# Graph network: sampled max-pooling layer, two graph-attention layers, one attention layer

A Trainium2 kernel in raw Bass, and a series of changes to it. Each change is traced through the code, then its result is given.

The kernel takes a batch of graphs through a maximum over sampled neighbours, two graph-attention layers and a masked attention layer, each followed by a normalisation. While the engines work on graph `b`, they already build the neighbour maximum of graph `b + 1`: the Tensor engine "picks" a neighbour slot by multiplying 0/1 matrices in `hot[0]` and `hot[1]` with the split features. For graphs after the first, `MADE_BY` says for each of 14 slots whether the Vector or the Scalar engine makes each chunk; for graph 0 the Vector engine makes all of them. After graph 0, a picked slot lands in the PSUM bank `spare`, or for the slots in `BESIDE` in `side[:, 512:1024]`, and `max_pick` folds it into `best_t`. Semaphores such as `hot_ready`, `hot_used` and `pick_maxed` order the engines against each other, and `settle()` drains the Vector engine against itself.

## The inputs

The reference program's inputs, by name, type and shape:

~~~text
x: float32 [8, 1024, 128]
adj: int32 [8, 1024, 1024]
L0_gnn_W: float32 [256, 128]
L0_gnn_b: float32 [128]
L1_gnn_W: float32 [128, 128]
L1_gnn_b: float32 [128]
L1_gnn_a: float32 [256]
L2_gnn_W: float32 [128, 128]
L2_gnn_a: float32 [256, 1]
L3_gnn_att_W: float32 [128, 128]
L3_gnn_W0: float32 [128, 128]
L3_gnn_b0: float32 [128]
L3_gnn_W1: float32 [128, 128]
L3_gnn_b1: float32 [128]
~~~

## The kernel

This version passes the check below. Parts that the changes do not touch are left out, as marked.

~~~python
import concourse.bass as bass
from concourse import mybir
from contextlib import ExitStack
F32 = mybir.dt.float32
BF16 = mybir.dt.bfloat16
F32R = mybir.dt.float32r
I32 = mybir.dt.int32
U32 = mybir.dt.uint32
ALU = mybir.AluOpType
ACT = mybir.ActivationFunctionType
AX = mybir.AxisListType
P = 128
SAMPLES = 25
NEG_SLOPE = 0.2
EPS = 1e-5
GROUP = 4
PARTS = 3
HALF = 4
RING = 3
LOWEST = -3.0e38
MASKED = 1000.0
GATHERED = (18, 18)
GATHERED_FIRST = 13
LATE = 6
PAUSE = 256
PAUSED = 1
PICKED = (SAMPLES - GATHERED[0], SAMPLES - GATHERED[1])
PICKS = PICKED[0] + PICKED[1]
MADE_BY = ("AA", "DA", "AA", "AA", "DD", "DA", "AA", "DD", "DA", "DD", "DD", "AA", "AA", "DD")
BESIDE = (1, 5, 6, 8, 13)
PICKED_FIRST = SAMPLES - GATHERED_FIRST
X_PARTS = 2
CHUNKS = 2
RSQRT_GUESS = float(0x5f3759df)
THIRD = 0.375 ** 0.5
class Signal:
    def __init__(self, ctx, nc, name, per, unit=1, ahead=0, first=None):
        self.sem = ctx.enter_context(nc.semaphore(name))
        self.per, self.unit, self.ahead = per, unit, ahead
        self.extra = 0 if first is None else first - per
    def at(self, b, k):
        extra = 0 if isinstance(b, int) and b == 0 else self.extra
        return b * (self.per * self.unit) + (k + self.ahead + extra) * self.unit
    def raised_by(self, instruction):
        return instruction.then_inc(self.sem, self.unit)
class Steps:
    def __init__(self, eng):
        self.settle = eng.drain
    def done(self, instruction):
        pass
    def link(self, instruction):
        self.settle()
FIRST_TILES = 12
FIRST_POOL = {3: 0, 7: 1, 10: 2, 12: 3, 14: 4, 17: 5, 20: 6, 23: 7}
FIRST_LISTS = 11
FIRST_FEEDS = {7: 0, 13: 1}
FEED_PLACE = {0: 0, 1: 1, 2: 2, 3: 7}
FEED = {0: (1, 2), 1: (1, 3), 2: (2, 0), 3: (2, 1)}
SIDE = {"layer 0": [("keys", 1, 1)],
# ... lines 60 to 73 left out
def gathered_slots(b, t):
    return GATHERED_FIRST if isinstance(b, int) and b == 0 else GATHERED[t // HALF]
def gathered_up_to(b, t):
    return sum(gathered_slots(b, i) for i in range(t % RING, t + 1, RING))
def chunks_made(engine, q, c=0):
    return sum(by.count(engine) for by in MADE_BY[:q]) + (MADE_BY[q][:c].count(engine) if c else 0)
def half_and_slot(b, q):
    if isinstance(b, int) and b == 0:
        return divmod(q, PICKED_FIRST)
    return (0, q) if q < PICKED[0] else (1, q - PICKED[0])
def wanted(b, q):
    h, slot = half_and_slot(b, q)
    return 2 * (gathered_slots(b, h * HALF) + slot) + 1
def late_rows(t):
    return LATE if t == 7 else 0
def tops(b):
    return -(-gathered_slots(b, 0) // 8) * 8
def ring_tiles(i, tiles):
    return len(range(i, tiles, RING))
def exists(b, ahead, graphs, in_loop):
    return in_loop or b + ahead < graphs
def build_graph_layers(nc, x, adj, w0, b0, w1, b1, a1, w2, a2, watt, w3a, b3a, w3b, b3b, out):
    B, N, C = x.shape
    T = N // P
    PAIRS = T // 2
    G = N // GROUP
    GP = P // GROUP
    LOOPED = B - 2
    TOP = tops(1)
# ... lines 103 to 107 left out
    with ExitStack() as ctx:
        def sb(name, shape, dt=F32):
            return ctx.enter_context(nc.sbuf_tensor(name, shape, dt))
        def ps(name, shape, dt=F32):
            return ctx.enter_context(nc.psum_tensor(name, shape, dt))
        def signal(name, per, unit=1, ahead=0, first=None):
            return Signal(ctx, nc, name, per, unit, ahead, first)
        ident = sb("ident", [P, P])
# ... lines 116 to 153 left out
        top_members = sb("top_members", [P, 2, TOP])
        missing = sb("missing", [P, 2, max(GATHERED)])
        row_base = sb("row_base", [P, 1])
        row_f = sb("row_f", [P, 2, max(GATHERED)])
        rows = sb("rows", [P, T, max(GATHERED)], U32)
        gathered = sb("gathered", [P, RING, max(GATHERED) * C])
        pause = sb("pause", [P, -(-max(GATHERED) // (4 * PAUSED)), PAUSE], BF16)
        running = sb("running", [P, T, N // 2], BF16)
        hot = [sb(f"hot{c}", [P, T // CHUNKS, N // 2], F32R) for c in range(CHUNKS)]
        x_parts = [sb(f"x_part{i}", [P, T, C], F32R) for i in range(X_PARTS)]
        best_t = sb("best_t", [P, N])
        pooled = sb("pooled", [P, T, C])
        xs = [sb(f"xs{i}", [P, T, C]) for i in range(2)]
        xt = sb("xt", [P, N])
        row_gain = sb("row_gain", [P, N])
        queries = row_gain
        work = sb("work", [P, 3, N])
        relu_part = work[:, 0, :].rearrange("p (t c) -> p t c", t=T)
        exp_part = work[:, 1, :].rearrange("p (t c) -> p t c", t=T)
# ... lines 173 to 215 left out
        def pick_bank(b, q):
            if isinstance(b, int) and b == 0:
                return big[:, 0:512] if q % 2 == 1 else spare[:, :]
            return side[:, 512:1024] if q in BESIDE else spare[:, :]
# ... lines 220 to 227 left out
        weights = ctx.enter_context(nc.semaphore("weights"))
        consts = ctx.enter_context(nc.semaphore("consts"))
        counting = ctx.enter_context(nc.semaphore("counting"))
        reps_ready = ctx.enter_context(nc.semaphore("reps_ready"))
        setup_psum = ctx.enter_context(nc.semaphore("setup_psum"))
        setup_done = ctx.enter_context(nc.semaphore("setup_done"))
# ... lines 234 to 250 left out
        gathers_begun = ctx.enter_context(nc.semaphore("gathers_begun"))
        loads_begun = ctx.enter_context(nc.semaphore("loads_begun"))
# ... lines 253 to 292 left out
        N_CONST = 11 + PICKED[0] + GROUP + HALF - 1
# ... lines 294 to 302 left out
        WEIGHTS_IN = 16 * len(loads)
        @block.sync
        def _(sp):
            def load_adj(b, t, freed=None, count=None):
                source = adj_tiles[b, t]
                if freed is not None:
                    sp.wait_ge(freed.sem, count)
                    sp.sem_inc(loads_begun, 1)
                adj_loaded[t % 2].raised_by(sp.dma_start(adj_in[:, t % 2, :], source))
            def turn(b, slot, t):
                sp.wait_ge(adj_converted.sem, adj_converted.at(b, t + 1))
                sp.sem_inc(loads_begun, 1)
                adj_t_ready[t % 2].raised_by(sp.dma_start_transpose(adj_t[slot][:, :, t * P:(t + 1) * P],
                                                                    adj_bf[:, t % 2, :]))
# ... lines 317 to 325 left out
            def load_next(b, t):
                load_adj(b, t, adj_converted, adj_converted.at(b, t - 1))
            def load_x(b, slot):
                if not (isinstance(b, int) and b < 2):
                    sp.wait_ge(out_stored.sem, out_stored.at(b - 1, 0))
                sp.dma_start(xs[slot][:, :, :], x_tiles[b]).then_inc(x_loaded[slot].sem, 16)
# ... lines 332 to 389 left out
        def _(pool):
# ... lines 391 to 403 left out
            for j in range(1, HALF):
                nc.gpsimd.tensor_copy(pack_w[:, j, j * GP:(j + 1) * GP], pack_w[:, 0, 0:GP]).then_inc(consts, 1)
            nc.gpsimd.memset(value_sum[:, C:C + 1], float(N)).then_inc(consts, 1)
            nc.gpsimd.memset(n_nodes[:, :], float(N)).then_inc(consts, 1)
            nc.gpsimd.memset(count_all[:, :], 2.0).then_inc(consts, 1)
            nc.gpsimd.memset(plus_one[:, :], 1.0).then_inc(consts, 1)
            for s in range(PICKED[0]):
                nc.gpsimd.memset(minus_count[:, s:s + 1], -float(wanted(1, s))).then_inc(consts, 1)
            steps = (count_through, 1), (count_rest, -1)
            for k, (table, step) in enumerate(steps):
# ... lines 414 to 448 left out
        def _(act):
            def convert(b, slot, pair, graph, place):
                for t in (2 * pair, 2 * pair + 1):
                    act.wait_ge(adj_loaded[t % 2].sem, adj_loaded[t % 2].at(graph, place + 1))
                    if not (isinstance(b, int) and b == 0 and t < 2):
                        act.wait_ge(adj_t_ready[t % 2].sem, adj_t_ready[t % 2].at(b, t // 2))
                    adj_converted.raised_by(nc.scalar.activation(
                        adj_bf[:, t % 2, :], adj_in[:, t % 2, :], ACT.Copy,
                        accum_out=degree[slot][:, t:t + 1]))
            def narrow(b, t, place):
                act.wait_ge(adj_loaded[t % 2].sem, adj_loaded[t % 2].at(b, place + t // 2 + 1))
                if t >= 2:
                    act.wait_ge(logits_psum.sem, logits_psum.at(b, t - 1))
                adj_narrowed.raised_by(nc.scalar.activation(
                    adj_less_1[:, t % 2, :], adj_in[:, t % 2, :], ACT.Identity, bias=minus_one[:, 0:1]))
            def take_count(b, h, j):
                act.wait_ge(count_psum.sem, count_psum.at(b, T * h + j + 1))
                if j == 0 and not (isinstance(b, int) and b == 0 and h == 0):
                    if h == 0 or isinstance(b, int) and b == 0:
                        act.wait_ge(hot_ready.sem, hot_ready.at(b, h * PICKED_FIRST * CHUNKS))
                        if not (isinstance(b, int) and b < 2):
                            act.wait_ge(hot_made.sem, hot_made.at(b, 0))
                    else:
                        act.wait_ge(hot_ready.sem, hot_ready.at(b, chunks_made("D", PICKED[0])))
                        act.wait_ge(hot_made.sem, hot_made.at(b, chunks_made("A", PICKED[0])))
                two_banks = h == 0 or isinstance(b, int) and b == 0
                bank = side[:, 0:512] if two_banks and j % 2 == 1 else spare[:, :]
                count_taken.raised_by(nc.scalar.copy(running[:, j, :], bank))
            def make_hot(b, q):
                h, s = half_and_slot(b, q)
                s += GATHERED[h] - GATHERED[0]
                per = T // CHUNKS
                for c in range(CHUNKS):
                    if MADE_BY[q][c] != "A":
                        continue
                    act.wait_ge(count_taken.sem, count_taken.at(b, T * h + per * (c + 1)))
                    act.wait_ge(hot_used.sem, hot_used.at(b, CHUNKS * (q - 1) + c + 1))
                    hot_apart.raised_by(nc.scalar.activation(
                        hot[c][:, :, :], running[:, per * c:per * (c + 1), :], ACT.Abs, bias=minus_count[:, s:s + 1]))
                    act.wait_ge(hot_apart.sem, hot_apart.at(b, chunks_made("A", q, c) + 1))
                    hot_made.raised_by(nc.scalar.activation(
                        hot[c][:, :, :], hot[c][:, :, :].bitcast(F32), ACT.Relu, scale=-1.0, bias=plus_one[:, 0:1]))
            def take_packed(b, pair):
                act.wait_ge(packed_ready.sem, packed_ready.at(b, pair + 1))
                if not (isinstance(b, int) and b == 1 and pair == 0):
                    act.wait_ge(packed_turned.sem, packed_turned.at(b, pair))
                packed_taken.raised_by(nc.scalar.copy(group_bits[:, :, :], packed[:, :, :]))
            def take_fed(b, layer, in_loop):
                ahead, pair = FEED[layer]
                if exists(b, ahead, B, in_loop):
                    take_packed(b + ahead, pair)
            def feed(b, slot, layer, in_loop):
                ahead, pair = FEED[layer]
                if exists(b, ahead, B, in_loop):
                    convert(b + ahead, (slot + ahead) % 2, pair, b, FEED_PLACE[layer])
            def take_xt(b, layer):
                if layer == 0 and not (isinstance(b, int) and b == 0):
                    act.wait_ge(x_normed.sem, x_normed.at(b, 0))
                for h in range(2):
                    act.wait_ge(x_turned.sem, x_turned.at(b, 2 * layer + h + 1))
                    xt_ready.raised_by(nc.scalar.activation(xt[:, halves[h]], low[:, halves[h]], ACT.Copy,
                                                            accum_out=x_sum[:, h:h + 1]))
            def norm_half(b, slot, layer):
                act.wait_ge(norm_scale.sem, norm_scale.at(b, layer + 1))
                for t in range(T // 2, T):
                    if layer == 3 and t == T - 1:
                        act.wait_ge(x_normed.sem, x_normed.at(b, 4))
                    last = nc.scalar.activation(xs[slot][:, t, :], xs[slot][:, t, :], ACT.Identity,
                                                scale=rstd[:, t:t + 1], bias=offset[:, t:t + 1])
                x_normed2.raised_by(last)
            def take_xw(b, step, src):
                for h in range(2):
                    tiles = slice(HALF * h, HALF * h + HALF)
                    act.wait_ge(xw_psum.sem, xw_psum.at(b, 2 * step + h + 1))
                    xw_ready.raised_by(nc.scalar.copy(values[:, tiles, 0:C], src[:, tiles, :]))
# ... lines 524 to 562 left out
            def graph(b, slot, in_loop):
# ... lines 564 to 567 left out
                if exists(b, 1, B, in_loop):
                    make_hot(b + 1, 0)
                take_fed(b, 0, in_loop)
                if exists(b, 1, B, in_loop):
                    make_hot(b + 1, 1)
                norm_half(b, slot, 0)
                gat(b, slot, 1, in_loop)
                gat(b, slot, 2, in_loop)
                take_xt(b, 3)
                act.wait_ge(q_psum.sem, q_psum.at(b, 1))
                q_ready.raised_by(nc.scalar.mul(queries[:, :], high, float(C) ** -0.5))
                place = 3 if exists(b, 2, B, in_loop) else 2 if exists(b, 1, B, in_loop) else -2
                for t in range(2):
                    narrow(b, t, place)
                take_xw(b, 0, low_t)
                for t in range(T + 2):
                    if t < T:
# ... lines 585 to 587 left out
                        att_exp.raised_by(nc.scalar.activation(work[:, t % 3, :], (low, high)[t % 2], ACT.Exp,
                                                               bias=neg_max[:, t:t + 1],
                                                               accum_out=row_sum[:, t:t + 1]))
                        if t + 2 < T:
                            narrow(b, t + 2, place)
# ... lines 593 to 595 left out
                if exists(b, 1, B, in_loop):
                    make_hot(b + 1, 11)
                for h in range(2):
                    act.wait_ge(att_heads.sem, att_heads.at(b, h + 1))
                    att_tanh.raised_by(nc.scalar.activation(xt[:, halves[h]], low[:, halves[h]], ACT.Tanh))
                take_xw(b, 1, high_t)
                feed(b, slot, 3, in_loop)
                if exists(b, 1, B, in_loop):
                    make_hot(b + 1, 12)
                act.wait_ge(att_tanh.sem, att_tanh.at(b, 2))
                act.wait_ge(xw_ready.sem, xw_ready.at(b, 4))
                for h in range(2):
                    tiles = slice(HALF * h, HALF * h + HALF)
                    act.wait_ge(att_heads.sem, att_heads.at(b, 2 + h + 1))
                    att_tanh.raised_by(nc.scalar.activation(head[:, tiles, :], low_t[:, tiles, :], ACT.Tanh))
                take_fed(b, 3, in_loop)
                if exists(b, 2, B, in_loop):
                    for j in range(T):
                        take_count(b + 2, 0, j)
                norm_half(b, slot, 3)
            def first_feed(b, pair):
                convert(b, b, pair, 0, b * T // 2 + pair - FIRST_TILES // 2)
            act.wait_ge(consts, N_CONST)
            att_tanh.raised_by(nc.scalar.mul(ident_masked[:, :], ident[:, :], MASKED))
            nc.scalar.copy(group_key[:, :], group_key_i).then_inc(setup_done, 1)
            for pair in range(3):
                first_feed(0, pair)
            act.wait_ge(setup_psum, 1)
            for l in range(2):
# ... lines 625 to 651 left out
        def _(pe):
# ... lines 653 to 675 left out
            def spare_counted(b, h):
                pe.wait_ge(count_taken.sem, count_taken.at(b, T * h + T))
            def spare_maxed(b, q):
                pe.wait_ge(pick_maxed.sem, pick_maxed.at(b, q + 1))
            def count(b, slot, h, j):
# ... lines 681 to 697 left out
            def count_first(b, slot):
                for j in range(T):
                    count_in_two(b, slot, 0, j)
            def pick_tiles(b, q, tiles):
                per = T // CHUNKS
                for m in tiles:
                    c = m // per
                    if m % per == 0:
                        if isinstance(b, int) and b == 0:
                            pe.wait_ge(hot_ready.sem, hot_ready.at(b, CHUNKS * q + c + 1))
                        elif MADE_BY[q][c] == "D":
                            pe.wait_ge(hot_ready.sem, hot_ready.at(b, chunks_made("D", q, c) + 1))
# ... lines 710 to 715 left out
                    if m % per == per - 1:
                        hot_used.raised_by(last)
            def pick(b, q):
                if q == 0:
                    pe.wait_ge(x_split.sem, x_split.at(b, 1))
                pick_tiles(b, q, range(T))
            def feed(b, slot, layer, in_loop):
                ahead, pair = FEED[layer]
                if exists(b, ahead, B, in_loop):
                    pack(b + ahead, (slot + ahead) % 2, pair)
            def add_bias(dst, i):
                for h in range(2):
                    nc.tensor.matmul(dst[:, HALF * h:HALF * h + HALF, :], ones_bf[:, :],
                                     bias_parts[:, i, :, :].to_broadcast([PARTS, HALF, P]),
                                     start=True, stop=False, skip_group_check=True)
            def project(dst, w, tiles, biased):
                for t in tiles:
                    last = nc.tensor.matmul(dst[:, t, :], xt[:, t * P:(t + 1) * P], w, start=not biased,
                                            stop=True, skip_group_check=True)
                return last
# ... lines 736 to 743 left out
            def gat(b, slot, layer, in_loop):
# ... lines 745 to 759 left out
                if exists(b, 1, B, in_loop):
                    spare_maxed(b + 1, 1 if layer == 1 else 5)
                for h in range(2):
                    last = nc.tensor.matmul(side[0:1, 512:512 + C], x_sum[:, h:h + 1], w, start=(h == 0),
# ... lines 764 to 769 left out
                if l == 0:
                    add_bias(high_t, 1)
                z_psum.raised_by(project(high_t, w, range(HALF), l == 0))
                z_psum.raised_by(project(high_t, w, range(HALF, T), l == 0))
                if exists(b, 1, B, in_loop):
                    if layer == 1:
                        spare_maxed(b + 1, 0)
                        pick(b + 1, 2)
                    else:
                        pe.wait_ge(sum_ready.sem, sum_ready.at(b, layer))
                        pick(b + 1, 6)
                pe.wait_ge(row_gain_ready.sem, row_gain_ready.at(b, layer))
                pe.wait_ge(sum_ready.sem, sum_ready.at(b, layer))
                for t in range(T):
                    if t == HALF:
                        pe.wait_ge(z_ready.sem, z_ready.at(b, layer))
                    nc.tensor.matmul(heads[:, t, 0:C + 1], iso_row[:, t * P:(t + 1) * P], value_sum[:, :],
                                     start=(t % 2 == 0), stop=False, skip_group_check=True)
                if not exists(b, 1, B, in_loop):
# ... lines 789 to 799 left out
                for j in range(T):
# ... lines 801 to 807 left out
                    if layer == 1 and j == HALF and exists(b, 1, B, in_loop):
                        spare_maxed(b + 1, 2)
                        pick(b + 1, 3)
                    if layer == 2 and exists(b, 1, B, in_loop):
                        if j == 0:
                            spare_maxed(b + 1, 4)
                        count(b + 1, 1 - slot, 1, j)
                if layer == 1:
                    if exists(b, 1, B, in_loop):
                        feed(b, slot, layer, in_loop)
                        spare_maxed(b + 1, 3)
                        pick(b + 1, 4)
                        pick(b + 1, 5)
                elif exists(b, 1, B, in_loop):
                    spare_counted(b + 1, 1)
# ... lines 823 to 826 left out
            def graph(b, slot, in_loop):
# ... lines 828 to 854 left out
                if exists(b, 1, B, in_loop):
                    feed(b, slot, 0, in_loop)
                    pick(b + 1, 0)
                pe.wait_ge(iso_ready.sem, iso_ready.at(b, 1))
                if exists(b, 1, B, in_loop):
                    pick(b + 1, 1)
                gat(b, slot, 1, in_loop)
                gat(b, slot, 2, in_loop)
# ... lines 863 to 871 left out
                pe.wait_ge(q_ready.sem, q_ready.at(b, 1))
                pe.wait_ge(xw_ready.sem, xw_ready.at(b, 2))
                def first_step(h, tiles):
                    for m in tiles:
                        last = nc.tensor.matmul(low[:, halves[h]], values[:, m, 0:C], probs_t[:, m, halves[h]],
                                                start=(m == 0), stop=(m == T - 1))
                    return last
                for t in range(T + 2):
                    if t == 2 and exists(b, 1, B, in_loop):
                        spare_maxed(b + 1, 8)
                        pick(b + 1, 9)
                    if t == 5 and exists(b, 1, B, in_loop):
                        spare_maxed(b + 1, 9)
                        pick(b + 1, 10)
                    if t < T:
                        if t >= 2:
                            pe.wait_ge(att_exp.sem, att_exp.at(b, t - 1))
                        pe.wait_ge(adj_narrowed.sem, adj_narrowed.at(b, t + 1))
                        for half in halves:
                            nc.tensor.matmul((low, high)[t % 2][:, half], queries[:, t * P:(t + 1) * P],
                                             xt[:, half], start=True, stop=False, skip_group_check=True)
                        for half in halves:
                            last = nc.tensor.matmul((low, high)[t % 2][:, half], ident_masked[:, :],
# ... lines 895 to 904 left out
                            pe.wait_ge(att_t_ready.sem, att_t_ready.at(b, t - 2))
                        for m in range(T):
                            last = nc.tensor.matmul(side_t[:, m, :], work[:, (t - 2) % 3, m * P:(m + 1) * P],
                                                    recip_diag[:, t % 2, :], start=True, stop=True)
                        att_turned.raised_by(last)
                att_heads.raised_by(first_step(0, range(4, T)))
                pe.wait_ge(att_t_ready.sem, att_t_ready.at(b, T))
                att_heads.raised_by(first_step(1, range(T)))
                if exists(b, 1, B, in_loop):
                    spare_maxed(b + 1, 10)
                    pick(b + 1, 11)
                add_bias(high_t, 3)
                for h in range(2):
                    pe.wait_ge(att_tanh.sem, att_tanh.at(b, h + 1))
                    xw_psum.raised_by(project(high_t, w3_sb[1][:, :], range(HALF * h, HALF * h + HALF), True))
                pe.wait_ge(xw_ready.sem, xw_ready.at(b, 4))
                for t in range(T):
                    for m in range(T):
                        last = nc.tensor.matmul(low_t[:, t, :], probs_t[:, m, t * P:(t + 1) * P], values[:, m, 0:C],
                                                start=(m == 0), stop=(m == T - 1))
                    if t % HALF == HALF - 1:
                        att_heads.raised_by(last)
                    if t == 5 and exists(b, 1, B, in_loop):
                        spare_maxed(b + 1, 11)
                        pick(b + 1, 12)
                if exists(b, 1, B, in_loop):
                    feed(b, slot, 3, in_loop)
                    pick(b + 1, 13)
                    if exists(b, 2, B, in_loop):
                        spare_maxed(b + 1, 12)
                        count_first(b + 2, slot)
            pe.wait_ge(consts, N_CONST)
            pe.wait_ge(setup_done, 1)
            for pair in range(3):
                pack(0, 0, pair)
            pe.wait_ge(weights, WEIGHTS_IN)
            pe.wait_ge(reps_ready, 1)
            for l in range(2):
                nc.tensor.transpose(side[:, l * P:(l + 1) * P], gat_w[l], ident[:, :])
# ... lines 944 to 958 left out
            for q in range(2 * PICKED_FIRST):
                if q >= 2:
                    spare_maxed(0, q - 2)
                if q == PICKED_FIRST - 1:
                    spare_maxed(0, q - 1)
                    for j in range(T):
                        count_in_two(0, 0, 1, j)
                        pick_tiles(0, q, [j])
                else:
                    if q == PICKED_FIRST:
                        spare_counted(0, 1)
                    pick(0, q)
                if q in FIRST_FEEDS:
                    pack(1, 1, FIRST_FEEDS[q])
            spare_maxed(0, 2 * PICKED_FIRST - 1)
            count_first(1, 1)
            with pe.Fori(0, LOOPED // 2) as two:
# ... lines 976 to 980 left out
        def _(dve):
            steps = Steps(dve)
            done, settle, link = steps.done, steps.settle, steps.link
            def bc(ap, shape):
                return ap.to_broadcast(shape)
# ... lines 986 to 1038 left out
            def sort_members(b, slot, pair):
                k = tops(b)
                top_lists(top_members, [members[:, i, :, 0:k] for i in range(2)], k)
# ... lines 1042 to 1055 left out
            def find_members(b, slot, pair):
                for stage in (split_keys, sort_members, list_rows):
                    stage(b, slot, pair)
# ... lines 1059 to 1096 left out
            def side_work(b, slot, place, in_loop):
                stages = {"keys": find_keys, "members": find_members, "pool": pool_tile,
                          "pool a": pool_first_half, "pool b": pool_second_half,
                          "members a": split_keys, "members b": sort_members, "members c": list_rows}
                for stage, ahead, i in SIDE[place]:
                    if exists(b, ahead, B, in_loop):
                        stages[stage](b + ahead, (slot + ahead) % 2, i)
# ... lines 1104 to 1110 left out
            def make_hot(b, q, chunks=range(CHUNKS)):
                h, s = half_and_slot(b, q)
                per = T // CHUNKS
                for c in chunks:
                    if not (isinstance(b, int) and b == 0) and MADE_BY[q][c] != "D":
                        continue
                    dve.wait_ge(count_taken.sem, count_taken.at(b, T * h + per * (c + 1)))
                    if q or not (isinstance(b, int) and b == 0):
                        dve.wait_ge(hot_used.sem, hot_used.at(b, CHUNKS * (q - 1) + c + 1))
                    hot_ready.raised_by(nc.vector.tensor_scalar(
                        hot[c][:, :, :], running[:, per * c:per * (c + 1), :],
                        float(wanted(b, q)), None, ALU.is_equal))
            def max_pick(b, q):
                h, s = half_and_slot(b, q)
                settle()
                dve.wait_ge(hot_used.sem, hot_used.at(b, CHUNKS * (q + 1)))
                picked = pick_bank(b, q)
                if s == 0:
                    pick_maxed.raised_by(nc.vector.tensor_copy(best_t[:, halves[h]], picked))
                else:
                    pick_maxed.raised_by(nc.vector.tensor_tensor(best_t[:, halves[h]], best_t[:, halves[h]],
                                                                 picked, ALU.max))
            def half_stats(slot, h):
                for t in range(HALF * h, HALF * h + HALF):
                    done(nc.vector.bn_stats(stats[:, t, :], xs[slot][:, t, :]))
            def layer_norm(slot):
                settle()
                for t in range(T):
                    done(nc.vector.bn_aggr(moments[:, t, :], stats[:, t, :]))
                settle()
                link(nc.vector.tensor_scalar(spread[:, :], moments[:, :, 1], EPS, None, ALU.add))
                link(nc.vector.tensor_scalar(rstd[:, :].bitcast(I32), spread[:, :].bitcast(I32), -0.5, RSQRT_GUESS,
                                             ALU.mult, ALU.add))
                link(nc.vector.tensor_tensor(error[:, :], rstd[:, :], rstd[:, :], ALU.mult))
                link(nc.vector.scalar_tensor_tensor(out=error[:, :], in0=error[:, :], scalar=-0.5,
                                                    in1=spread[:, :], op0=ALU.mult, op1=ALU.mult))
                link(nc.vector.scalar_tensor_tensor(out=rstd[:, :], in0=error[:, :], scalar=1.5,
                                                    in1=rstd[:, :], op0=ALU.add, op1=ALU.mult))
                link(nc.vector.tensor_tensor(error[:, :], rstd[:, :], rstd[:, :], ALU.mult))
                link(nc.vector.scalar_tensor_tensor(out=error[:, :], in0=error[:, :], scalar=-THIRD,
                                                    in1=spread[:, :], op0=ALU.mult, op1=ALU.mult))
                link(nc.vector.scalar_tensor_tensor(out=error[:, :], in0=error[:, :], scalar=THIRD * 10 / 3,
                                                    in1=error[:, :], op0=ALU.add, op1=ALU.mult))
                link(nc.vector.scalar_tensor_tensor(out=rstd[:, :], in0=error[:, :], scalar=1.875,
                                                    in1=rstd[:, :], op0=ALU.add, op1=ALU.mult))
                norm_scale.raised_by(nc.vector.scalar_tensor_tensor(
                    out=offset[:, :], in0=moments[:, :, 0], scalar=-1.0, in1=rstd[:, :],
                    op0=ALU.mult, op1=ALU.mult))
                for t in range(T // 2):
                    last = nc.vector.tensor_scalar(xs[slot][:, t, :], xs[slot][:, t, :], moments[:, t, 0:1],
                                                   rstd[:, t:t + 1], ALU.subtract, ALU.mult)
                x_normed.raised_by(last)
            def gat(b, slot, layer, in_loop):
                picks = exists(b, 1, B, in_loop)
                if picks:
                    for q in (0, 1) if layer == 1 else (4, 5):
# ... lines 1167 to 1177 left out
                done(nc.vector.tensor_scalar(col_gap[:, :], cols[:, 1, :], score_bias[:, l:l + 1], neg_top[:, 0:1],
                                             ALU.add, ALU.add))
                link(nc.vector.tensor_scalar(crest[:, :], top_score[:, 0:1], neg_top[:, 0:1], 0.0,
                                             ALU.subtract, ALU.max))
                nc.vector.tensor_scalar(row_shift[:, :], crest[:, :], neg_top[:, 0:1], NEG_SLOPE - 1.0,
                                        ALU.add, ALU.mult)
                shifts_ready.raised_by(nc.vector.tensor_scalar(col_shift[:, :], crest[:, :], NEG_SLOPE - 1.0, None,
                                                               ALU.mult))
                dve.wait_ge(row_gain_ready.sem, row_gain_ready.at(b, layer))
                for j in range(T):
                    gat_probs.raised_by(nc.vector.scalar_tensor_tensor(
                        out=probs_t[:, j, :], in0=row_gain[:, :], scalar=col_gain[:, j:j + 1],
                        in1=adj_t[slot][:, j, :], op0=ALU.max, op1=ALU.mult))
                if picks:
                    max_pick(b + 1, 2 if layer == 1 else 6)
                side_work(b, slot, f"gat {layer} heads", in_loop)
                if picks and layer == 1:
                    make_hot(b + 1, 4)
                    max_pick(b + 1, 3)
                if picks and layer == 2:
                    make_hot(b + 1, 7, [0])
                def take_heads(h):
                    tiles = slice(HALF * h, HALF * h + HALF)
                    dve.wait_ge(gat_heads.sem, gat_heads.at(b, (l * T + HALF * h + HALF) // 2))
                    link(nc.vector.reciprocal(recip[:, tiles], heads[:, tiles, C]))
                    head_scaled.raised_by(nc.vector.tensor_tensor(
                        relu_part[:, tiles, :], heads[:, tiles, 0:C],
                        recip[:, tiles].rearrange("p (t a) -> p t a", a=1).to_broadcast([P, HALF, C]), ALU.mult))
                def add_heads(h):
                    tiles = slice(4 * h, 4 * h + 4)
                    dve.wait_ge(head_scaled.sem, head_scaled.at(b, 2 * l + h + 1))
                    link(nc.vector.scalar_tensor_tensor(out=xs[slot][:, tiles, :], in0=relu_part[:, tiles, :],
                                                        scalar=0.0, in1=xs[slot][:, tiles, :],
                                                        op0=ALU.max, op1=ALU.add))
                    dve.wait_ge(elu_ready.sem, elu_ready.at(b, 2 * l + h + 1))
                    link(nc.vector.scalar_tensor_tensor(out=xs[slot][:, tiles, :], in0=exp_part[:, tiles, :],
                                                        scalar=-1.0, in1=xs[slot][:, tiles, :],
                                                        op0=ALU.mult, op1=ALU.add))
                    half_stats(slot, h)
                if picks:
                    for h in range(2):
                        take_heads(h)
                    if layer == 2:
                        make_hot(b + 1, 7, [1])
                    add_heads(0)
                    make_hot(b + 1, 5 if layer == 1 else 8)
                    add_heads(1)
                else:
                    for h in range(2):
                        take_heads(h)
                        add_heads(h)
                layer_norm(slot)
            def graph(b, slot, in_loop):
                flat = xs[slot][:, :, :].rearrange("p t c -> p (t c)")
                side_work(b, slot, "layer 0", in_loop)
# ... lines 1233 to 1238 left out
                for h in range(2):
                    dve.wait_ge(sage_psum.sem, sage_psum.at(b, h + 1))
                    link(nc.vector.scalar_tensor_tensor(out=flat[:, halves[h]], in0=low[:, halves[h]], scalar=0.0,
                                                        in1=flat[:, halves[h]], op0=ALU.max, op1=ALU.add))
                    half_stats(slot, h)
                if exists(b, 1, B, in_loop):
                    make_hot(b + 1, 1)
                layer_norm(slot)
                gat(b, slot, 1, in_loop)
                gat(b, slot, 2, in_loop)
                picks = exists(b, 1, B, in_loop)
                if picks:
                    max_pick(b + 1, 7)
                    max_pick(b + 1, 8)
                    make_hot(b + 1, 9)
                side_work(b, slot, "attention", in_loop)
                for t in range(T + 1):
                    if t < T:
                        dve.wait_ge(logits_psum.sem, logits_psum.at(b, t + 1))
                        row_max.raised_by(nc.vector.tensor_reduce(neg_max[:, t:t + 1], (low, high)[t % 2], AX.X,
                                                                  ALU.max, negate=True))
                    if t >= 1:
                        dve.wait_ge(att_exp.sem, att_exp.at(b, t))
                        link(nc.vector.reciprocal(recip[:, t - 1:t], row_sum[:, t - 1:t]))
                        if t >= 3:
                            dve.wait_ge(att_turned.sem, att_turned.at(b, t - 2))
                        diag_ready.raised_by(nc.vector.tensor_scalar(
                            recip_diag[:, (t + 1) % 2, :], ident[:, :], recip[:, t - 1:t], None, ALU.mult))
                    if t == 4 and picks:
                        max_pick(b + 1, 9)
                        make_hot(b + 1, 10)
                    if t == 7 and picks:
                        max_pick(b + 1, 10)
                    if f"tile {t}" in SIDE:
                        side_work(b, slot, f"tile {t}", in_loop)
                side_work(b, slot, "steps", in_loop)
                if picks:
                    max_pick(b + 1, 11)
                side_work(b, slot, "last step", in_loop)
                for h in range(2):
                    dve.wait_ge(att_tanh.sem, att_tanh.at(b, 2 + h + 1))
                    link(nc.vector.tensor_tensor(
                        flat[:, halves[h]], flat[:, halves[h]],
                        head[:, HALF * h:HALF * h + HALF, :].rearrange("p t c -> p (t c)"), ALU.add))
                    half_stats(slot, h)
                    if h == 0:
                        side_work(b, slot, "half", in_loop)
                        if picks:
                            make_hot(b + 1, 13)
                            max_pick(b + 1, 12)
                side_work(b, slot, "end", in_loop)
                if picks:
                    max_pick(b + 1, 13)
                layer_norm(slot)
            x_normed.raised_by(nc.vector.memset(row_base[:, :], 0.0))
            dve.wait_ge(consts, N_CONST)
            settle()
            dve.wait_ge(setup_done, 1)
            for pair in range(2):
                find_keys(0, 0, pair)
                find_members(0, 0, pair)
            dve.wait_ge(weights, WEIGHTS_IN)
            for l in range(2):
# ... lines 1302 to 1305 left out
            for k in range(PARTS):
# ... lines 1307 to 1309 left out
                if k == 0:
                    last = nc.vector.tensor_scalar(bias_parts[:, :, :, :], bias_part, ident[0:PARTS, 0:1], None,
                                                   ALU.mult)
                else:
                    last = nc.vector.scalar_tensor_tensor(
                        out=bias_parts[:, :, :, :], in0=bias_part, scalar=ident[0:PARTS, k:k + 1],
                        in1=bias_parts[:, :, :, :], op0=ALU.mult, op1=ALU.add)
                settle()
            for stage in (find_keys, find_members):
                stage(0, 0, 2)
            split_x(0, 0)
            make_hot(0, 0)
            for stage in (find_keys, find_members):
                stage(0, 0, 3)
            for q in range(1, 2 * PICKED_FIRST + 1):
                if q % PICKED_FIRST:
                    make_hot(0, q)
                max_pick(0, q - 1)
                if q in FIRST_POOL:
                    pool_tile(0, 0, FIRST_POOL[q])
                if q == PICKED_FIRST:
                    make_hot(0, q)
                if q == FIRST_LISTS:
                    find_keys(1, 1, 0)
# ... lines 1334 to 1341 left out
_INS = ['x', 'adj', 'L0_gnn_W', 'L0_gnn_b', 'L1_gnn_W', 'L1_gnn_b', 'L1_gnn_a', 'L2_gnn_W', 'L2_gnn_a',
        'L3_gnn_att_W', 'L3_gnn_W0', 'L3_gnn_b0', 'L3_gnn_W1', 'L3_gnn_b1']
def kernel(**inputs):
# ... lines 1345 to 1350 left out
    for name in _INS:
        a = _np.ascontiguousarray(inputs[name])
        arrays[f"in_{name}_dram"] = a
        args.append(nc.dram_tensor(f"in_{name}_dram", a.shape, _mybir.dt.from_np(a.dtype), kind="ExternalInput").ap())
    out = nc.dram_tensor("out_0_dram", inputs["x"].shape, _mybir.dt.float32, kind="ExternalOutput").ap()
# ... lines 1356 to 1359 left out
~~~

## The check

Each version is built for the chip and then run in the instruction-level simulator with its race detector on. The run must end, and the outputs must be finite and agree with the reference within bounds. A version can fail by a data race (a PSUM bank conflict among them), a semaphore race, a deadlock, NaN or inf, wrong values, a read of memory that it has not written, or a refusal by the build. The simulator fills memory that was never written with NaN and refuses most reads of bytes that still belong to an earlier tile.

## Change 1, to the kernel above

This one passes the check and is taken as given; a later change starts from it.

~~~diff
--- before.py
+++ after.py
@@ -160,6 +160,7 @@
         pause = sb("pause", [P, -(-max(GATHERED) // (4 * PAUSED)), PAUSE], BF16)
         running = sb("running", [P, T, N // 2], BF16)
         hot = [sb(f"hot{c}", [P, T // CHUNKS, N // 2], F32R) for c in range(CHUNKS)]
+        hot_sum = sb("hot_sum", [P, CHUNKS])
         x_parts = [sb(f"x_part{i}", [P, T, C], F32R) for i in range(X_PARTS)]
         best_t = sb("best_t", [P, N])
         pooled = sb("pooled", [P, T, C])
@@ -1119,7 +1120,7 @@
                         dve.wait_ge(hot_used.sem, hot_used.at(b, CHUNKS * (q - 1) + c + 1))
                     hot_ready.raised_by(nc.vector.tensor_scalar(
                         hot[c][:, :, :], running[:, per * c:per * (c + 1), :],
-                        float(wanted(b, q)), None, ALU.is_equal))
+                        float(wanted(b, q)), None, ALU.is_equal, ALU.add, accum_out=hot_sum[:, c:c + 1]))
             def max_pick(b, q):
                 h, s = half_and_slot(b, q)
                 settle()
~~~

## Change 2, to the kernel above

~~~diff
--- before.py
+++ after.py
@@ -1218,9 +1218,10 @@
                     for h in range(2):
                         take_heads(h)
                     if layer == 2:
-                        make_hot(b + 1, 7, [1])
+                        make_hot(b + 1, 7)
                     add_heads(0)
-                    make_hot(b + 1, 5 if layer == 1 else 8)
+                    if layer == 1:
+                        make_hot(b + 1, 5)
                     add_heads(1)
                 else:
                     for h in range(2):
@@ -1249,8 +1250,7 @@
                 picks = exists(b, 1, B, in_loop)
                 if picks:
                     max_pick(b + 1, 7)
-                    max_pick(b + 1, 8)
-                    make_hot(b + 1, 9)
+                    make_hot(b + 1, 8)
                 side_work(b, slot, "attention", in_loop)
                 for t in range(T + 1):
                     if t < T:
~~~

The change makes the second `make_hot` call for slot 7 cover both chunks, moves slot 8's `make_hot` behind `max_pick(b + 1, 7)`, and removes `max_pick(b + 1, 8)` and `make_hot(b + 1, 9)` there. Two things are to be checked: whether `hot_ready` is raised once for each chunk that `pick_tiles` counts, and whether `pick_maxed` reaches every value that `spare_maxed` waits for.

In `gat` for layer 2, `make_hot(b + 1, 7, [0])` stands before `take_heads`, and the later call now takes both chunks, so `hot[0]` is written twice for slot 7. `chunks_made("D", 7)` is 4, so `pick_tiles` starts chunk 0 at `hot_ready` 5, which the first call raises. The second write waits for `count_taken` and for `hot_used` 13, the use of chunk 0 of slot 6; both already held for the first call. Nothing ties it to the matmuls of slot 7. The Tensor engine reads `hot[0]` after count 5 while the Vector engine rewrites it, unordered. The extra increment also makes 6, at which `pick_tiles` takes `hot[1]` before chunk 1 is written.

`pick_maxed` fails too. `max_pick(b + 1, 7)` is the eighth fold, and the ninth now comes at `t == 4`. The Tensor engine's trip `t == 2` waits in `spare_maxed(b + 1, 8)` for nine before issuing the logits of tile 2, and the Vector engine waits for those logits before it reaches `t == 4`. That circle closes in the attention loop, after `gat`, so the race on `hot[0]` is met first.

Verdict: it fails with a data race.

Result: the version failed with a data race.

~~~text
RaceCondition: Single-core race (core 0)
READ(hot0) without proper synchronization with prior op WRITE(hot0) which is DVE instruction #500, but this READ is only synchronized with DVE instructions through #495.
Prior Instruction I-8632 : DVE TensorScalarPtr wait:S[hot_used]>=R[DVE_tmp_8614] out=[dt.float32r@hot0_set:[[2048, 128], [1, 2048]]] in=[dt.bfloat16@running_set:[[4096, 128], [1, 2048]], 37] op0=AluOpType.is_equal reverse0=False op1=AluOpType.bypass reverse1=False apply_transpose=False is_tensor_scalar_addr=False is_scalar_tensor_tensor=False is_tensor_tensor_scan=False negate_second_output=False  update:S[hot_ready]++1
[cut]
~~~

## Change 3, to the kernel above

~~~diff
--- before.py
+++ after.py
@@ -878,11 +878,11 @@
                     return last
                 for t in range(T + 2):
                     if t == 2 and exists(b, 1, B, in_loop):
+                        spare_maxed(b + 1, 7)
+                        pick(b + 1, 8)
+                    if t == 5 and exists(b, 1, B, in_loop):
                         spare_maxed(b + 1, 8)
                         pick(b + 1, 9)
-                    if t == 5 and exists(b, 1, B, in_loop):
-                        spare_maxed(b + 1, 9)
-                        pick(b + 1, 10)
                     if t < T:
                         if t >= 2:
                             pe.wait_ge(att_exp.sem, att_exp.at(b, t - 1))
@@ -911,8 +911,8 @@
                 pe.wait_ge(att_t_ready.sem, att_t_ready.at(b, T))
                 att_heads.raised_by(first_step(1, range(T)))
                 if exists(b, 1, B, in_loop):
-                    spare_maxed(b + 1, 10)
-                    pick(b + 1, 11)
+                    spare_maxed(b + 1, 9)
+                    pick(b + 1, 10)
                 add_bias(high_t, 3)
                 for h in range(2):
                     pe.wait_ge(att_tanh.sem, att_tanh.at(b, h + 1))
@@ -924,14 +924,13 @@
                                                 start=(m == 0), stop=(m == T - 1))
                     if t % HALF == HALF - 1:
                         att_heads.raised_by(last)
-                    if t == 5 and exists(b, 1, B, in_loop):
+                if exists(b, 1, B, in_loop):
+                    feed(b, slot, 3, in_loop)
+                    spare_maxed(b + 1, 10)
+                    pick(b + 1, 11)
+                    pick(b + 1, 12)
+                    if exists(b, 2, B, in_loop):
                         spare_maxed(b + 1, 11)
-                        pick(b + 1, 12)
-                if exists(b, 1, B, in_loop):
-                    feed(b, slot, 3, in_loop)
-                    pick(b + 1, 13)
-                    if exists(b, 2, B, in_loop):
-                        spare_maxed(b + 1, 12)
                         count_first(b + 2, slot)
             pe.wait_ge(consts, N_CONST)
             pe.wait_ge(setup_done, 1)
~~~

The change lowers by one the slots that the Tensor engine picks during attention, and ends the graph with picks 11 and 12 and a `spare_maxed` of 11. Two things are to be checked: whether every slot is picked once, so that `hot_used` counts the slots `make_hot` and `max_pick` expect, and whether `max_pick` has read `spare` before `pick(b + 1, 12)` and `count_first` overwrite it.

In the kernel above, the Tensor engine's trip `t == 2` opens with `spare_maxed(b + 1, 8)`, the ninth `pick_maxed`. `max_pick(b + 1, 8)` gives it only after `hot_used` 18, so slot 8 is picked before that trip. The diff leaves that earlier pick and adds `pick(b + 1, 8)` at `t == 2`. There are still 14 picks and 28 increments, but slot 8 counts twice and slot 13 never.

On the Vector engine `make_hot(b + 1, 9)` follows `max_pick(b + 1, 8)` ahead of the attention loop; its write of `hot[0]` waits for `hot_used` 17, which the first pick of slot 8 raises. The second pick waits for eight folds through `spare_maxed(b + 1, 7)` and for `hot_ready` 7. Both hold before slot 9 is made. Its matmuls read `hot[0]` while the Vector engine writes slot 9 there, with no order between them.

Slots 11 and 12 both land in `spare`. `pick(b + 1, 12)` follows `pick(b + 1, 11)` with no `spare_maxed(b + 1, 11)` between them, and the wait in front of `count_first` is for slot 11's fold, not slot 12's. Those faults stand at the graph's end, behind the race at `t == 2`.

Verdict: it fails with a data race.

Result: the version failed with a data race.

~~~text
RaceCondition: Single-core race (core 0)
READ(hot0) without proper synchronization with prior op WRITE(hot0) which is DVE instruction #538, but this READ is only synchronized with DVE instructions through #536.
Prior Instruction I-8703 : DVE TensorScalarPtr wait:S[hot_used]>=R[DVE_tmp_8700] out=[dt.float32r@hot0_set:[[2048, 128], [1, 2048]]] in=[dt.bfloat16@running_set:[[4096, 128], [1, 2048]], 41] op0=AluOpType.is_equal reverse0=False op1=AluOpType.bypass reverse1=False apply_transpose=False is_tensor_scalar_addr=False is_scalar_tensor_tensor=False is_tensor_tensor_scan=False negate_second_output=False  update:S[hot_ready]++1
[cut]
~~~

## Change 4, on top of change 1

~~~diff
--- before.py
+++ after.py
@@ -879,11 +879,11 @@
                     return last
                 for t in range(T + 2):
                     if t == 2 and exists(b, 1, B, in_loop):
+                        spare_maxed(b + 1, 7)
+                        pick(b + 1, 8)
+                    if t == 5 and exists(b, 1, B, in_loop):
                         spare_maxed(b + 1, 8)
                         pick(b + 1, 9)
-                    if t == 5 and exists(b, 1, B, in_loop):
-                        spare_maxed(b + 1, 9)
-                        pick(b + 1, 10)
                     if t < T:
                         if t >= 2:
                             pe.wait_ge(att_exp.sem, att_exp.at(b, t - 1))
@@ -912,8 +912,8 @@
                 pe.wait_ge(att_t_ready.sem, att_t_ready.at(b, T))
                 att_heads.raised_by(first_step(1, range(T)))
                 if exists(b, 1, B, in_loop):
-                    spare_maxed(b + 1, 10)
-                    pick(b + 1, 11)
+                    spare_maxed(b + 1, 9)
+                    pick(b + 1, 10)
                 add_bias(high_t, 3)
                 for h in range(2):
                     pe.wait_ge(att_tanh.sem, att_tanh.at(b, h + 1))
@@ -925,14 +925,13 @@
                                                 start=(m == 0), stop=(m == T - 1))
                     if t % HALF == HALF - 1:
                         att_heads.raised_by(last)
-                    if t == 5 and exists(b, 1, B, in_loop):
+                if exists(b, 1, B, in_loop):
+                    feed(b, slot, 3, in_loop)
+                    spare_maxed(b + 1, 10)
+                    pick(b + 1, 11)
+                    pick(b + 1, 12)
+                    if exists(b, 2, B, in_loop):
                         spare_maxed(b + 1, 11)
-                        pick(b + 1, 12)
-                if exists(b, 1, B, in_loop):
-                    feed(b, slot, 3, in_loop)
-                    pick(b + 1, 13)
-                    if exists(b, 2, B, in_loop):
-                        spare_maxed(b + 1, 12)
                         count_first(b + 2, slot)
             pe.wait_ge(consts, N_CONST)
             pe.wait_ge(setup_done, 1)
~~~

The change gives the Tensor engine's attention part picks 8 to 10 in place of 9 to 11, and puts picks 11 and 12 after the last `feed`. Two things are to be checked: whether `hot` holds the slot that each `pick` names and stays unwritten until `hot_used` is raised, and whether `spare` is read by `max_pick` before the next `pick` or `count_first` writes it.

Before the attention loop the Vector engine runs `max_pick(b + 1, 7)`, `max_pick(b + 1, 8)` and `make_hot(b + 1, 9)`. In the version it starts from, the trip `t == 2` waits for the fold of slot 8, and that fold waits for `hot_used` 18, so slot 8 has been picked by then. The diff removes no pick of slot 8 and issues another at `t == 2`. `make_hot(b + 1, 9)` waits for `hot_used` 17 before it overwrites `hot[0]`, and the first pick has raised it. The repeated pick asks for `hot_ready` 7, raised when slot 8 was made, and for the eighth `pick_maxed`, raised by `max_pick(b + 1, 7)`. Neither waits for slot 9's write to finish or holds that write back. The matmuls read `hot[0]` while it changes from slot 8 to slot 9: a data race.

`spare` is unprotected too. `pick_bank` gives it to slots 11 and 12, which are picked in succession with no wait for the fold of 11, and `count_first` follows behind `spare_maxed(b + 1, 11)`, not 12. This happens after the last `feed`, later on the queue than `t == 2`.

Verdict: it fails with a data race.

Result: the version failed with a data race.

~~~text
RaceCondition: Single-core race (core 0)
READ(hot0) without proper synchronization with prior op WRITE(hot0) which is DVE instruction #538, but this READ is only synchronized with DVE instructions through #536.
Prior Instruction I-8703 : DVE TensorScalarPtr wait:S[hot_used]>=R[DVE_tmp_8700] out=[dt.float32r@hot0_set:[[2048, 128], [1, 2048]], dt.float32@hot_sum_set:[[2, 128], [1, 1]]] in=[dt.bfloat16@running_set:[[4096, 128], [1, 2048]], 41] op0=AluOpType.is_equal reverse0=False op1=AluOpType.add reverse1=False apply_transpose=False is_tensor_scalar_addr=False is_scalar_tensor_tensor=False is_tensor_tensor_scan=False negate_second_output=False  update:S[hot_ready]++1
[cut]
~~~
